# A change to a kernel

A Trainium2 kernel in raw Bass. Each change is traced through the code before it is run; then its result is given, and at the end why.

## The inputs

From the reference program:

~~~python
kernel_name = 'mk_vit_tower_d1_tok_img768_r4_26435b'
~~~

The reference program's inputs, by name, type and shape:

~~~text
x: float32 [16, 3, 96, 96]
L0_tok_W: float32 [768, 192]
L0_tok_b: float32 [192]
L0_tok_positions: float32 [1, 192, 14, 14]
L0_tok_cls_embedding: float32 [1, 1, 192]
L0_attn_w_qkv: float32 [576, 192]
L0_attn_w_proj: float32 [192, 192]
L0_attn_b_proj: float32 [192]
L0_ffn_router_w: float32 [16, 192]
L0_ffn_router_b: float32 [16]
L0_ffn_corr_bias: float32 [16]
L0_ffn_gWg: float32 [16, 192, 96]
L0_ffn_gbg: float32 [16, 96]
L0_ffn_gWu: float32 [16, 192, 96]
L0_ffn_gbu: float32 [16, 96]
L0_ffn_gWd: float32 [16, 96, 192]
L0_ffn_gbd: float32 [16, 192]
L0_ffn_sWg: float32 [192, 192]
L0_ffn_sbg: float32 [192]
L0_ffn_sWu: float32 [192, 192]
L0_ffn_sbu: float32 [192]
L0_ffn_sWd: float32 [192, 192]
L0_ffn_sbd: float32 [192]
~~~

## The kernel

This version passes the check below. Parts that the changes do not touch are left out, as marked.

~~~python
import numpy as np
import concourse.bass as bass
from concourse import mybir
from contextlib import ExitStack
IMAGES, CHANNELS, SIDE, PATCH = 16, 3, 96, 16
GRID = SIDE // PATCH
POS_SIDE = 14
D = 192
TOK = GRID * GRID + 1
T = IMAGES * TOK
TILES = [(t, min(128, T - t)) for t in range(0, T, 128)]
NT = len(TILES)
PATCH_K = CHANNELS * PATCH * PATCH // 128
HEAD, HALF_D = 16, D // 2
SLOT = 64
EVEN = TOK + 1
HALF_T = T // 2
HALF_I = IMAGES // 2
PAIRS = IMAGES // 2
EXPERTS, GROUPS, INNER = 16, 4, 96
PER_GROUP = EXPERTS // GROUPS
TOP_GROUPS, TOP_K, SCALE = 2, 4, 2.5
ROUTED, SHARED = EXPERTS * INNER, 2 * INNER
HID = ROUTED + SHARED
BLOCKS = [(a, min(128, SHARED - a)) for a in range(0, SHARED, 128)]
SHARED_MB = len(BLOCKS)
BLOCKS += [(a, 128) for a in range(SHARED, HID, 128)]
MB = len(BLOCKS)
PARTS = [(0, 2 * 128), (2 * 128, T - 2 * 128)]
PART_MAX = max(n for _, n in PARTS)
EARLY = 5
UNITS = [(m, j) for j in range(2) for m in range(EARLY)] + [(m, j) for m in range(EARLY, MB) for j in range(2)]
NU = len(UNITS)
LN_EPS, L1_EPS, SUM_EPS = 1e-5, 1e-12, 1e-20
XW = 3 * D + EXPERTS
XW_SPLITS = [(0, 2 * D), (2 * D, D + EXPERTS)]
CROWS = 2 * EXPERTS + 1
PAD, TAKEN = -3e38, 3e38
def rows_of(m):
    return BLOCKS[m][1]
_at = 0
COLS = {}
for _name, _n in (("token_is_patch", NT), ("b", D), ("base", NT * D), ("ident", 128), ("blocks", D), ("b_proj", D), ("w_proj", 2 * D), ("router_b", 1), ("corr", EXPERTS),
                  ("before", GROUPS * GROUPS), ("after", GROUPS * GROUPS), ("gate_b", MB), ("up_b", MB)):
    COLS[_name] = (_at, _at + _n)
    _at += _n
BASE_COLS = COLS["base"][0] + 2 * D
FIRST_COLS = COLS["blocks"][0]
SMALL_COLS = _at
CHUNK = 2
CHUNKS = MB // CHUNK
RAW_SLOTS = 3
ROUTE_AT, LAG = 12, 2
WEIGHED = [u for u in range(NU) if UNITS[u][0] < SHARED_MB] + [u for u in range(NU) if UNITS[u][0] >= SHARED_MB]
N_SHARED_UNITS = 2 * SHARED_MB
FIRST_OF, LAST_OF = ([WEIGHED.index(UNITS.index((m, j))) for m in range(MB)] for j in range(2))
BY_POOL = list(range(6, 13))
SCORES_AT, CHOOSE_AT = 7, 10
SPLIT_AHEAD = 4
FIRST_SPLITS = 6
SPLIT_AT = {0: 6, 2: 7}
SPLIT_AT.update({2 * m - SPLIT_AHEAD: m for m in range(8, MB)})
DOWN_SPLITS = 4
def by_vector(u):
    return u + 1 - sum(p <= u for p in BY_POOL)
def steps():
    at, step, w = [], 0, 0
    while w < NU:
        now = []
        while w < NU and len(now) < 2 and WEIGHED[w] <= step - LAG and (w < N_SHARED_UNITS or step >= ROUTE_AT):
            now.append(w)
            w += 1
        at.append(now)
        step += 1
    when = {w: s for s, now in enumerate(at) for w in now}
    down = {}
    for m in range(MB):
        for tiles, w in (((0, 1), FIRST_OF[m]), ((2, 3, 4), LAST_OF[m])) if m == MB - 1 else ((range(NT), LAST_OF[m]),):
            down.setdefault(max(when[w] + 2, ROUTE_AT + m), []).append((m, list(tiles)))
    return at, down
WEIGH_AT, DOWN_AT = steps()
STEPS = max(DOWN_AT) + 1
WEIGH_AT += [[]] * (STEPS - len(WEIGH_AT))
WARMING = 7
MOE_SLOTS = 8
T_SLOTS, S_SLOTS, H_SLOTS, BLOCK_SLOTS = 12, 2, 3, 3
def tower(nc, patches, patch_w_in, small, x_w, moe_w, down_w, down_b, spread, out):
    dt = mybir.dt
    f32, f32r = dt.float32, dt.float32r
    ALU = mybir.AluOpType
    ACT = mybir.ActivationFunctionType
    AX = mybir.AxisListType
    with ExitStack() as ctx:
        def sb(name, shape, t=f32):
            return ctx.enter_context(nc.sbuf_tensor(name, shape, t))
        def sem(name):
            return ctx.enter_context(nc.semaphore(name))
        patch_sb = sb("patch_sb", [128, PATCH_K * (T + D)])
        small_sb = sb("small_sb", [128, SMALL_COLS])
        xw_raw = sb("xw_raw", [128, 2, XW])
        moe_raw = sb("moe_raw", [128, RAW_SLOTS, CHUNK * 512])
        down_raw = patch_sb[:, 0:MB * D].rearrange("p (m d) -> p m d", d=D)
        down_b_raw = sb("down_b_raw", [CROWS, D])
        spread_raw = patch_sb[0:CROWS, MB * D:MB * D + ROUTED]
        xw_hi = sb("xw_hi", [128, 2, XW], f32r)
        xw_lo = sb("xw_lo", [128, 2, XW], f32r)
        moe_hi = sb("moe_hi", [128, MOE_SLOTS, 512], f32r)
        moe_lo = sb("moe_lo", [128, MOE_SLOTS, 512], f32r)
        down_hi = sb("down_hi", [128, MB, D], f32r)
        down_lo = sb("down_lo", [128, MB, D], f32r)
        down_b_hi = sb("down_b_hi", [CROWS, D], f32r)
        down_b_lo = sb("down_b_lo", [CROWS, D], f32r)
        spread_sb = sb("spread_sb", [CROWS, ROUTED], f32r)
        h_tok = sb("h_tok", [128, NT, D])
        h2_tok = sb("h2_tok", [128, NT, D])
        stats = sb("stats", [128, 2, 6])
        mean_var = sb("mean_var", [128, 2 * NT, 2])
        root = sb("root", [128, 2 * NT, 6])
        normed = sb("normed", [128, 3, D])
        split_tok = sb("split_tok", [128, 3, 2 * D], f32r)
        out_tok = sb("out_tok", [128, 2, D])
        x1T = sb("x1T", [128, 3, IMAGES, SLOT], f32r)
        x2T = x1T[:, :, :, :].rearrange("p i m t -> p i (m t)")[:, :, 0:T]
        sums = sb("sums", [HALF_D, 2, 2, 2, HALF_I])
        scale_qk = sb("scale_qk", [HALF_D, 2, 2, HALF_I])
        kv_tok = sb("kv_tok", [128, 4, 2 * D])
        wide = sb("wide", [128, max(IMAGES * D + 2 * T, T_SLOTS * PART_MAX)])
        kv_blocks = wide[0:HALF_D, 0:IMAGES * D].rearrange("p (i d) -> p i d", d=D)
        qT = wide[0:HALF_D, IMAGES * D:IMAGES * D + 2 * T].rearrange("p (m t) -> p m t", t=T)
        idle = wide[:, 0:64].bitcast(dt.bfloat16)
        prod = wide[:, 0:T_SLOTS * PART_MAX].rearrange("p (s t) -> p s t", t=PART_MAX)
        attn_hi = sb("attn_hi", [HALF_D, 2, T], f32r)
        attn_lo = sb("attn_lo", [HALF_D, 2, T], f32r)
        w_proj_hi = sb("w_proj_hi", [HALF_D, 2, D], f32r)
        w_proj_lo = sb("w_proj_lo", [HALF_D, 2, D], f32r)
        scoresT = sb("scoresT", [EXPERTS, T])
        scores = sb("scores", [128, NT, EXPERTS])
        choice = sb("choice", [128, NT, EXPERTS])
        pair_sums = sb("pair_sums", [128, NT * GROUPS, 6])
        group_s = sb("group_s", [128, NT, GROUPS])
        beaten = sb("beaten", [128, 2, NT, GROUPS * GROUPS])
        rank = sb("rank", [128, NT, GROUPS])
        masked = sb("masked", [128, NT, EXPERTS + TOP_K])
        top8 = sb("top8", [128, NT, 8])
        taken8 = sb("taken8", [128, NT, 8])
        marked = sb("marked", [128, NT, EXPERTS + TOP_K])
        weight = sb("weight", [128, NT, EXPERTS])
        w_sum = sb("w_sum", [128, 3, NT])
        combine = sb("combine", [128, NT, EXPERTS])
        combine_split = sb("combine_split", [128, NT, CROWS], f32r)
        combineT = sb("combineT", [CROWS, T], f32r)
        sig_g = sb("sig_g", [128, S_SLOTS, PART_MAX])
        up_b = sb("up_b", [128, 2, PART_MAX])
        hid = xw_raw[:, :, :].rearrange("p i n -> p (i n)")[:, 0:H_SLOTS * PART_MAX].rearrange("p (s t) -> p s t", t=PART_MAX)
        hid_hi = sb("hid_hi", [128, BLOCK_SLOTS, T], f32r)
        hid_lo = sb("hid_lo", [128, BLOCK_SLOTS, T], f32r)
        ps = ctx.enter_context(nc.psum_tensor("ps", [128, 8, 512], f32))
        def col(name):
            a, b = COLS[name]
            return small_sb[:, a:b]
        ident = col("ident")
        base = col("base").rearrange("p (t d) -> p t d", d=D)
        patch_w = patch_sb[:, PATCH_K * T:PATCH_K * (T + D)].rearrange("p (k d) -> p k d", d=D)
        w_proj = col("w_proj").rearrange("p (m d) -> p m d", d=D)
        split_f = split_tok[:, :, :].bitcast(f32)
        combine_split_f = combine_split[:, :, :].bitcast(f32)
        s_patch_0 = [sem(f"s_patch_0_{i}") for i in range(2)]
        s_patch = [sem(f"s_patch{t}") for t in range(NT)]
        s_patch_w = [sem(f"s_patch_w{i}") for i in range(2)]
        s_first, s_second, s_small = sem("s_first"), sem("s_second"), sem("s_small")
        s_xw, s_consts = sem("s_xw"), sem("s_consts")
        s_idle = sem("s_idle")
        s_moe_in = [sem(f"s_moe_in{i}") for i in range(RAW_SLOTS)]
        s_down_in = sem("s_down_in")
        s_moe_hi, s_moe_lo = sem("s_moe_hi"), sem("s_moe_lo")
        s_xw_hi, s_xw_lo = sem("s_xw_hi"), sem("s_xw_lo")
        s_down_hi, s_down_lo = sem("s_down_hi"), sem("s_down_lo")
        s_spread = sem("s_spread")
        s_zero = sem("s_zero")
        s_base = sem("s_base")
        s_embed = sem("s_embed")
        s_var = sem("s_var")
        s_root = sem("s_root")
        s_normed = sem("s_normed")
        s_tok_hi, s_tok_lo = sem("s_tok_hi"), sem("s_tok_lo")
        s_turned = sem("s_turned")
        s_xT = sem("s_xT")
        s_k, s_q = sem("s_k"), sem("s_q")
        s_qk_summed, s_q_copied, s_scale, s_qT = sem("s_qk_summed"), sem("s_q_copied"), sem("s_scale"), sem("s_qT")
        s_w_proj_hi, s_w_proj_lo = sem("s_w_proj_hi"), sem("s_w_proj_lo")
        s_kv, s_kv_tok = sem("s_kv"), sem("s_kv_tok")
        s_outer, s_blocks = sem("s_outer"), sem("s_blocks")
# ... lines 193 to 206 left out
        s_stored = [sem(f"s_stored{i}") for i in range(2)]
        s_dve, s_pool = sem("s_dve"), sem("s_pool")
        block = ctx.enter_context(nc.Block())
        @block.sync
        def _(sp):
            def load_small(a, b, sem_):
                sp.dma_start(small_sb[:, a:b], small[:, a:b]).then_inc(sem_, 16)
            def load_patches(t):
                a, n = TILES[t]
                sp.dma_start(patch_sb[:, PATCH_K * a:PATCH_K * (a + n)],
                             patches[:, PATCH_K * a:PATCH_K * (a + n)]).then_inc(s_patch[t], 16)
            def load_first_patches(i):
                n = PATCH_K // 2 * TILES[0][1]
                sp.dma_start(patch_sb[:, n * i:n * (i + 1)], patches[:, n * i:n * (i + 1)]).then_inc(s_patch_0[i], 16)
            half_w = PATCH_K * D // 2
            def load_patch_w(i):
                sp.dma_start(patch_sb[:, PATCH_K * T + half_w * i:PATCH_K * T + half_w * (i + 1)],
                             patch_w_in[:, half_w * i:half_w * (i + 1)]).then_inc(s_patch_w[i], 16)
            load_patch_w(0)
            load_first_patches(0)
            load_patch_w(1)
            load_first_patches(1)
            load_small(0, BASE_COLS, s_first)
            load_patches(1)
            load_patches(2)
            load_small(BASE_COLS, FIRST_COLS, s_second)
            load_patches(3)
            sp.dma_start(xw_raw[:, :, :], x_w).then_inc(s_xw, 16)
            load_patches(4)
            load_small(FIRST_COLS, SMALL_COLS, s_small)
            for c in range(CHUNKS):
                if c >= RAW_SLOTS:
                    sp.wait_ge(s_moe_hi, CHUNK * (c - RAW_SLOTS + 1))
                    sp.wait_ge(s_moe_lo, CHUNK * (c - RAW_SLOTS + 1))
                a = 512 * CHUNK * c
                sp.dma_start(moe_raw[:, c % RAW_SLOTS, :], moe_w[:, a:a + 512 * CHUNK]).then_inc(s_moe_in[c % RAW_SLOTS], 16)
                if c == RAW_SLOTS - 1:
                    sp.dma_start(down_b_raw[:, :], down_b).then_inc(s_consts, 16)
                    sp.wait_ge(s_embed, NT)
                    sp.dma_start(spread_raw, spread).then_inc(s_consts, 16)
                    sp.dma_start(down_raw, down_w).then_inc(s_down_in, 16)
            for t, (a, n) in enumerate(TILES):
                sp.wait_ge(s_out_tok, t + 1)
                sp.dma_start(out[a:a + n, :], out_tok[0:n, t % 2, :]).then_inc(s_stored[t % 2], 16)
            for i in range(2):
                sp.wait_ge(s_stored[i], 16 * len(range(i, NT, 2)))
# ... lines 253 to 255 left out
        def _(pe):
            def product(o, hi, lo, x, tokens_are_weights=False):
                terms = ((hi[0], 0), (lo[0], 0), (hi[0], 2), (hi[1], 1), (lo[1], 1))
                for i, (w, part) in enumerate(terms):
                    a, b = (x(part), w) if tokens_are_weights else (w, x(part))
                    last = pe.matmul(o, a, b, start=(i == 0), stop=(i == len(terms) - 1))
                return last
            def x_weights(a, b):
                return [xw_hi[:, i, a:b] for i in range(2)], [xw_lo[:, i, a:b] for i in range(2)]
            def embed(t):
                a, n = TILES[t]
                if t >= 1:
                    pe.wait_ge(s_patch[t], 16)
# ... lines 269 to 278 left out
            def turn(t):
                a, n = TILES[t % NT]
                if t == 0:
                    pe.wait_ge(s_second, 16)
# ... lines 283 to 292 left out
            def qk(j):
                pe.wait_ge(s_xT, 3 if j == 0 else NT)
                if j == 0:
                    pe.wait_ge(s_xw_hi, 1)
                    pe.wait_ge(s_xw_lo, 2)
                    pe.wait_ge(s_zero, 1)
                else:
                    pe.wait_ge(s_qk_summed, 4)
# ... lines 301 to 307 left out
            def kv(p):
                if p == 0:
                    pe.wait_ge(s_xw_hi, 2)
                    pe.wait_ge(s_xw_lo, 4)
                    pe.wait_ge(s_h, NT)
                if p == 4:
                    pe.wait_ge(s_xT, NT)
                if p >= 2:
                    pe.wait_ge(s_kv_tok, p - 1)
                product(ps[:, p % 2, 0:2 * D], *x_weights(D, 3 * D),
                        lambda i: x1T[:, i, 2 * p:2 * p + 2, :].rearrange("p m t -> p (m t)"), True).then_inc(s_kv, 1)
# ... lines 319 to 348 left out
            def project(t):
                a, n = TILES[t]
                half = 1 if a + n <= HALF_T else 2
                pe.wait_ge(s_attn_hi, 2 * half)
# ... lines 353 to 365 left out
            def router(j):
                a, n = PARTS[j]
                pe.wait_ge(s_xT, NT + 2 if j == 0 else 2 * NT)
                pe.wait_ge(s_attn_lo, 4)
                product(ps[0:EXPERTS, 7 if j == 0 else 4, 0:n], *x_weights(3 * D, XW),
                        lambda i: x2T[:, i, a:a + n]).then_inc(s_logits, 1)
            def turn_scores():
                pe.wait_ge(s_scoresT, 2)
                for t, (a, n) in enumerate(TILES):
                    last = pe.transpose(ps[0:n, 5, EXPERTS * t:EXPERTS * (t + 1)], scoresT[:, a:a + n],
                                        ident[0:EXPERTS, 0:EXPERTS])
                last.then_inc(s_scores_ps, 1)
            def hidden(u, at, bank, done):
                m, j = UNITS[u]
                a, n = PARTS[j]
                r = rows_of(m)
                at *= r
                hi, lo = moe_hi[:, m % MOE_SLOTS, :], moe_lo[:, m % MOE_SLOTS, :]
                product(ps[0:r, bank + u % 2, 0:n],
                        [hi[:, at:at + r], hi[:, at + r:at + 2 * r]], [lo[:, at:at + r], lo[:, at + r:at + 2 * r]],
                        lambda i: x2T[:, i, a:a + n]).then_inc(done, 1)
# ... lines 387 to 399 left out
            def up(u):
                if u >= 2:
                    if u - 2 in BY_POOL:
                        pe.wait_ge(s_up_copied, BY_POOL.index(u - 2) + 1)
                    else:
                        pe.wait_ge(s_prod, by_vector(u - 2))
                hidden(u, 2, 2, s_up)
            def spread_combine(w):
                m, j = UNITS[WEIGHED[w]]
                if m < SHARED_MB:
                    return
                a, n = PARTS[j]
                pe.wait_ge(s_hid, w)
                c = BLOCKS[m][0] - SHARED
                pe.matmul(ps[:, 7, 0:n], spread_sb[:, c:c + 128], combineT[:, a:a + n],
                          start=True, stop=True).then_inc(s_spread_ps, 1)
            def turn_combine():
                pe.wait_ge(s_combine, 1)
                for t, (a, n) in enumerate(TILES):
                    bank, c = (7, 128 * t) if t < 4 else (6, 0)
                    last = pe.transpose(ps[0:CROWS, bank, c:c + n], combine_split_f[0:n, t, :], ident[0:n, 0:n])
                last.then_inc(s_combine_ps, 1)
            def gather(t):
                return ps[0:TILES[t][1], 4 + t // 2, D * (t % 2):D * (t % 2 + 1)]
            def down_bias():
                pe.wait_ge(s_combineT, 2)
                pe.wait_ge(s_down_hi, 1 + DOWN_SPLITS)
                pe.wait_ge(s_down_lo, 1 + DOWN_SPLITS)
                for t, (a, n) in enumerate(TILES):
                    for i, w in enumerate((down_b_hi, down_b_lo)):
                        pe.matmul(gather(t), combineT[:, a:a + n], w[:, :], start=(i == 0 and t % 2 == 0), stop=False,
                                  skip_group_check=True)
            def down(m, tiles):
                r = rows_of(m)
                upto = LAST_OF[m] if TILES[tiles[-1]][0] >= PARTS[1][0] else FIRST_OF[m]
                pe.wait_ge(s_hid_hi, upto + 1)
                pe.wait_ge(s_hid_lo, upto + 1)
                for t in tiles:
                    a, n = TILES[t]
                    for i, (x, w) in enumerate(((hid_hi, down_hi), (hid_hi, down_lo), (hid_lo, down_hi))):
                        last = pe.matmul(gather(t), x[0:r, m % BLOCK_SLOTS, a:a + n], w[0:r, m, :], start=False,
                                         stop=(m == MB - 1 and i == 2), skip_group_check=True)
                    if m == MB - 1:
                        last.then_inc(s_down, 1)
                if m < MB - 1:
                    last.then_inc(s_block_down, 1)
            pe.wait_ge(s_idle, 1)
            for _ in range(WARMING):
                pe.matmul(ps[:, 7, :], idle, idle.unsqueeze(1).broadcast_to([128, 4, 128]), start=True, stop=True)
            embed(0)
            embed(1)
            embed(2)
            embed(3)
            turn(0)
            embed(4)
            turn(1)
            turn(2)
            qk(0)
            kv(0)
            turn(3)
            kv(1)
            turn(4)
            kv(2)
            outer(0)
            qk(1)
            outer(1)
            kv(3)
            outer(2)
            outer(3)
            kv(4)
            attend(0, 0)
            kv(5)
            outer(4)
            attend(0, 1)
            kv(6)
            kv(7)
            outer(5)
            project(0)
            outer(6)
            project(1)
            outer(7)
            attend(1, 0)
            attend(1, 1)
            turn(5)
            project(2)
            turn(6)
            project(3)
            project(4)
            for step in range(STEPS):
                if step == 2:
                    router(0)
                    turn(7)
                if step == 3:
                    turn(8)
                if step == 4:
                    turn(9)
                if step == 5:
                    router(1)
                if step == 6:
                    turn_scores()
                if step == ROUTE_AT:
                    turn_combine()
                    down_bias()
                    pe.wait_ge(s_spread, 1)
                weigh_now = WEIGH_AT[step]
                for w in weigh_now[:1]:
                    spread_combine(w)
                if step < NU:
                    gate(step)
                for w in weigh_now[1:]:
                    spread_combine(w)
                if step < NU:
                    up(step)
                for m, tiles in DOWN_AT.get(step, []):
                    down(m, tiles)
        @block.scalar
        def _(act):
            def root_of(t):
                n = TILES[t % NT][1]
                act.wait_ge(s_var, t + 1)
                act.activation(root[0:n, t, 1:2], root[0:n, t, 0:1], ACT.Sqrt).then_inc(s_root, 1)
            def high_of(t):
                n = TILES[t % NT][1]
                act.wait_ge(s_normed, t + 1)
                if t >= 3:
                    act.wait_ge(s_turned, t - 2)
                act.activation(split_tok[0:n, t % 3, 0:D], normed[0:n, t % 3, :], ACT.Copy).then_inc(s_tok_hi, 1)
            def take_xT(t):
                a, n = TILES[t % NT]
                act.wait_ge(s_turned, t + 1)
                turned = ps[:, turn_bank[t], 0:384].rearrange("p (i t) -> p i t", i=3)
                if t >= NT:
                    last = act.activation(x2T[:, :, a:a + n], turned[:, :, 0:n], ACT.Copy)
                else:
                    first, end = -(-a // TOK), (a + n) // TOK
                    k = first * TOK - a
                    w = (end - first) * TOK
                    if k:
                        act.activation(x1T[:, :, first - 1, TOK - k:TOK], turned[:, :, 0:k], ACT.Copy)
                    for i in range(3):
                        last = act.activation(x1T[:, i, first:end, 0:TOK],
                                              turned[:, i, k:k + w].rearrange("p (m t) -> p m t", t=TOK), ACT.Copy)
                    if k + w < n:
                        last = act.activation(x1T[:, :, end, 0:n - k - w], turned[:, :, k + w:n], ACT.Copy)
                last.then_inc(s_xT, 1)
            def split_moe(m):
                c = m // CHUNK
                w = 4 * rows_of(m)
                act.wait_ge(s_moe_in[c % RAW_SLOTS], 16 * (c // RAW_SLOTS + 1))
                if m >= MOE_SLOTS:
                    act.wait_ge(s_up, 1 + max(u for u in range(NU) if UNITS[u][0] == m - MOE_SLOTS))
                act.activation(moe_hi[:, m % MOE_SLOTS, 0:w], moe_raw[:, c % RAW_SLOTS, 512 * (m % CHUNK):512 * (m % CHUNK) + w],
                               ACT.Copy).then_inc(s_moe_hi, 1)
            def copy_q(j):
                for m in range(2):
                    act.wait_ge(s_q, 2 * j + m + 1)
                    act.wait_ge(s_qk_summed, 4 * j + m + 3)
                    act.activation(qT[:, m, HALF_T * j:HALF_T * (j + 1)].rearrange("p (i t) -> p i t", t=TOK),
                                   ps[0:HALF_D, 6 + m, 0:HALF_I * EVEN].rearrange("p (i t) -> p i t", t=EVEN)[:, :, 0:TOK],
                                   ACT.Copy).then_inc(s_q_copied, 1)
            def copy_kv(p):
                act.wait_ge(s_kv, p + 1)
                if p >= 4:
                    act.wait_ge(s_outer, p - 3)
                act.activation(kv_tok[:, p % 4, :], ps[:, p % 2, 0:2 * D], ACT.Copy).then_inc(s_kv_tok, 1)
            def high_attn(j, m):
                act.wait_ge(s_attn, 2 * j + m + 1)
                act.activation(attn_hi[:, m, HALF_T * j:HALF_T * (j + 1)], ps[0:HALF_D, 6 + m, 0:HALF_T],
                               ACT.Copy).then_inc(s_attn_hi, 1)
            def split_down(i):
                a, n = MB * i // DOWN_SPLITS, MB * (i + 1) // DOWN_SPLITS
                act.activation(down_hi[:, a:n, :], down_raw[:, a:n, :], ACT.Copy).then_inc(s_down_hi, 1)
            for t in range(NT):
                root_of(t)
                if t >= 1:
                    high_of(t - 1)
                if t == 2:
                    act.wait_ge(s_xw, 16)
                    for c, n in XW_SPLITS:
                        act.activation(xw_hi[:, :, c:c + n], xw_raw[:, :, c:c + n], ACT.Copy).then_inc(s_xw_hi, 1)
                if t >= 2:
                    take_xT(t - 2)
            high_of(4)
            copy_q(0)
            copy_kv(0)
            take_xT(3)
            copy_kv(1)
            take_xT(4)
            copy_kv(2)
            copy_q(1)
            act.wait_ge(s_small, 16)
            act.activation(w_proj_hi[:, :, :], w_proj[0:HALF_D, :, :], ACT.Copy).then_inc(s_w_proj_hi, 1)
            split_moe(0)
            copy_kv(3)
            split_moe(1)
            copy_kv(4)
            split_moe(2)
            split_moe(3)
            high_attn(0, 0)
            copy_kv(5)
            split_moe(4)
            high_attn(0, 1)
            copy_kv(6)
            split_moe(5)
            copy_kv(7)
            act.wait_ge(s_consts, 32)
            act.activation(down_b_hi[:, :], down_b_raw[:, :], ACT.Copy).then_inc(s_down_hi, 1)
            act.wait_ge(s_down_in, 16)
            split_down(0)
            split_down(1)
            root_of(5)
            act.activation(spread_sb[:, :], spread_raw, ACT.Copy).then_inc(s_spread, 1)
            root_of(6)
            high_of(5)
            high_attn(1, 0)
            high_attn(1, 1)
            high_of(6)
            take_xT(5)
            take_xT(6)
            root_of(7)
            split_down(2)
            root_of(8)
            high_of(7)
            split_down(3)
            root_of(9)
            high_of(8)
            def sigmoid(u):
                m, j = UNITS[u]
                n, r = PARTS[j][1], rows_of(m)
                act.wait_ge(s_gate, u + 1)
                if u >= S_SLOTS:
                    act.wait_ge(s_gated, u - S_SLOTS + 1)
                act.activation(sig_g[0:r, u % S_SLOTS, 0:n], ps[0:r, u % 2, 0:n], ACT.Sigmoid,
                               bias=col("gate_b")[0:r, m:m + 1]).then_inc(s_sig, 1)
            def scores_of(j):
                a, n = PARTS[j]
                act.wait_ge(s_logits, j + 1)
                act.activation(scoresT[:, a:a + n], ps[0:EXPERTS, 7 if j == 0 else 4, 0:n], ACT.Sigmoid,
                               bias=col("router_b")[0:EXPERTS, :]).then_inc(s_scoresT, 1)
            def high_hid(w):
                m, j = UNITS[WEIGHED[w]]
                (a, n), r = PARTS[j], rows_of(m)
                act.wait_ge(s_hid, w + 1)
                if m >= BLOCK_SLOTS:
                    act.wait_ge(s_block_down, m - BLOCK_SLOTS + 1)
                act.activation(hid_hi[0:r, m % BLOCK_SLOTS, a:a + n], hid[0:r, w % H_SLOTS, 0:n],
                               ACT.Copy).then_inc(s_hid_hi, 1)
            def copy_up(u):
                m, j = UNITS[u]
                n, r, i = PARTS[j][1], rows_of(m), BY_POOL.index(u)
                act.wait_ge(s_up, u + 1)
                if i >= 2:
                    act.wait_ge(s_prod_pool, i - 1)
                act.activation(up_b[0:r, i % 2, 0:n], ps[0:r, 2 + u % 2, 0:n], ACT.Identity,
                               bias=col("up_b")[0:r, m:m + 1]).then_inc(s_up_copied, 1)
            for step in range(STEPS):
                if step < NU:
                    sigmoid(step)
                    if step in BY_POOL:
                        copy_up(step)
                if step == 0:
                    high_of(9)
                if step == 1:
                    scores_of(0)
                    take_xT(7)
                if step == 2:
                    take_xT(8)
                if step == 3:
                    take_xT(9)
                if step == 4:
                    scores_of(1)
                if step >= 1:
                    for w in WEIGH_AT[step - 1]:
                        high_hid(w)
                if step in SPLIT_AT:
                    split_moe(SPLIT_AT[step])
            for w in WEIGH_AT[STEPS - 1]:
                high_hid(w)
        @block.gpsimd
        def _(pool):
            def low(o, x, hi, done):
                pool.tensor_tensor(o, x, hi.bitcast(f32), ALU.subtract).then_inc(done, 1)
            def split_moe(m):
                c = m // CHUNK
                w = 4 * rows_of(m)
                pool.wait_ge(s_moe_hi, m + 1)
                low(moe_lo[:, m % MOE_SLOTS, 0:w], moe_raw[:, c % RAW_SLOTS, 512 * (m % CHUNK):512 * (m % CHUNK) + w],
                    moe_hi[:, m % MOE_SLOTS, 0:w], s_moe_lo)
            def low_tok(t):
                n = TILES[t % NT][1]
                pool.wait_ge(s_tok_hi, t + 1)
                pool.tensor_tensor(split_tok[0:n, t % 3, D:D + 64], normed[0:n, t % 3, 128:D],
                                   split_f[0:n, t % 3, 128:D], ALU.subtract)
                pool.tensor_tensor(split_tok[0:n, t % 3, D + 64:2 * D], normed[0:n, t % 3, 0:128],
                                   split_f[0:n, t % 3, 0:128], ALU.subtract).then_inc(s_tok_lo, 1)
            def low_down(i):
                a, n = MB * i // DOWN_SPLITS, MB * (i + 1) // DOWN_SPLITS
                pool.wait_ge(s_down_hi, i + 2)
                low(down_lo[:, a:n, :], down_raw[:, a:n, :], down_hi[:, a:n, :], s_down_lo)
            def scale_q(j):
                for m in range(2):
                    q = qT[:, m, HALF_T * j:HALF_T * (j + 1)].rearrange("p (i t) -> p i t", t=TOK)
                    pool.wait_ge(s_q_copied, 2 * j + m + 1)
                    pool.wait_ge(s_scale, j + 1)
                    pool.tensor_tensor(q, q, scale_qk[:, j, m, :].unsqueeze(2).broadcast_to([HALF_D, HALF_I, TOK]),
                                       ALU.mult).then_inc(s_qT, 1)
            links = [0]
            def link(ins):
                links[0] += 1
                ins.then_inc(s_pool, 1)
                pool.wait_ge(s_pool, links[0])
            pool.memset(x1T[:, :, :, TOK:SLOT].bitcast(f32), 0.0)
            pool.memset(scores[:, :, :], 0.0)
            pool.memset(masked[:, :, :], PAD)
            pool.memset(taken8[:, :, :], PAD)
            pool.memset(combine_split[:, :, 2 * EXPERTS:CROWS].bitcast(f32), 1.0).then_inc(s_zero, 1)
            low_tok(0)
            low_tok(1)
            for t in range(2, NT + 1):
                c, n = XW_SPLITS[(t - 2) // 2]
                pool.wait_ge(s_xw_hi, (t - 2) // 2 + 1)
                i = t % 2
                low(xw_lo[:, i, c:c + n], xw_raw[:, i, c:c + n], xw_hi[:, i, c:c + n], s_xw_lo)
                if t < NT:
                    low_tok(t)
            scale_q(0)
            pool.wait_ge(s_small, 16)
            for t, (a, n) in enumerate(TILES):
                pool.wait_ge(s_h, t + 1)
                pool.tensor_tensor(h2_tok[0:n, t, :], h_tok[0:n, t, :], col("b_proj")[0:n, :], ALU.add).then_inc(s_hb, 1)
            scale_q(1)
            pool.wait_ge(s_w_proj_hi, 1)
            low(w_proj_lo[:, :, :], w_proj[0:HALF_D, :, :], w_proj_hi[:, :, :], s_w_proj_lo)
            for m in range(FIRST_SPLITS):
                split_moe(m)
            pool.wait_ge(s_down_hi, 1)
            low(down_b_lo[:, :], down_b_raw[:, :], down_b_hi[:, :], s_down_lo)
            low_down(0)
            low_tok(5)
            low_tok(6)
            low_down(1)
            low_tok(7)
            low_tok(8)
            low_tok(9)
            low_down(2)
            low_down(3)
            def mask_groups():
                pool.wait_ge(s_beaten, 2)
                for i, order in enumerate(("before", "after")):
                    ins = pool.tensor_tensor(beaten[:, i, :, :], beaten[:, i, :, :],
                                             col(order).unsqueeze(1).broadcast_to([128, NT, GROUPS * GROUPS]), ALU.mult)
                link(ins)
                link(pool.tensor_tensor(beaten[:, 0, :, :], beaten[:, 0, :, :], beaten[:, 1, :, :], ALU.add))
                by = beaten[:, 0, :, :].rearrange("p t (g o) -> p (t g) o", o=GROUPS)
                link(pool.tensor_tensor(by[:, :, 0:2], by[:, :, 0:2], by[:, :, 2:4], ALU.add))
                link(pool.tensor_tensor(rank[:, :, :].rearrange("p t g -> p (t g)").unsqueeze(2),
                                        by[:, :, 0:1], by[:, :, 1:2], ALU.add))
                link(pool.tensor_scalar(rank[:, :, :], rank[:, :, :], TOP_GROUPS - 0.5, None, ALU.is_lt))
                g = rank[:, :, :].unsqueeze(3).broadcast_to([128, NT, GROUPS, PER_GROUP])
                link(pool.tensor_tensor(choice[:, :, :].rearrange("p t (g e) -> p t g e", e=PER_GROUP),
                                        choice[:, :, :].rearrange("p t (g e) -> p t g e", e=PER_GROUP), g, ALU.mult))
                pool.tensor_scalar(masked[:, :, 0:EXPERTS], choice[:, :, :], 0.0, None, ALU.add).then_inc(s_masked, 1)
            for step in range(STEPS):
                if step == SCORES_AT:
                    mask_groups()
                if step in BY_POOL:
                    i = BY_POOL.index(step)
                    m, j = UNITS[step]
                    n, r = PARTS[j][1], rows_of(m)
                    p = prod[0:r, step % T_SLOTS, 0:n]
                    pool.wait_ge(s_gated, step + 1)
                    pool.wait_ge(s_up_copied, i + 1)
                    pool.tensor_tensor(p, p, up_b[0:r, i % 2, 0:n], ALU.mult).then_inc(s_prod_pool, 1)
                for w in WEIGH_AT[step]:
                    m, j = UNITS[WEIGHED[w]]
                    (a, n), r = PARTS[j], rows_of(m)
                    pool.wait_ge(s_hid_hi, w + 1)
                    low(hid_lo[0:r, m % BLOCK_SLOTS, a:a + n], hid[0:r, w % H_SLOTS, 0:n],
                        hid_hi[0:r, m % BLOCK_SLOTS, a:a + n], s_hid_lo)
                if step in SPLIT_AT:
                    split_moe(SPLIT_AT[step])
        @block.vector
        def _(dve):
            links = [0]
            def mark(ins):
                links[0] += 1
                ins.then_inc(s_dve, 1)
                return links[0]
            def link(ins):
                dve.wait_ge(s_dve, mark(ins))
            def layer_norm(tiles, first, h, between=None):
                for i in range(len(tiles) + 1):
                    new = first + tiles[i] if i < len(tiles) else None
                    old = first + tiles[i - 1] if 1 <= i <= len(tiles) else None
                    if new is not None:
                        t, n = new, TILES[new % NT][1]
                        row, s_row = h(t % NT)
                    if old is not None:
                        o, k = old, TILES[old % NT][1]
                        v, r, g, y = (root[0:k, o, c:c + 1] for c in (0, 1, 2, 3))
                        dve.wait_ge(s_root, o + 1)
                        g_at = mark(dve.reciprocal(g, r))
                    if new is not None:
                        dve.wait_ge(*s_row)
                        a = mark(dve.bn_stats(stats[0:n, t % 2, :], row))
                    if old is not None:
                        dve.wait_ge(s_dve, g_at)
                        y_at = mark(dve.scalar_tensor_tensor(out=y, in0=g, scalar=v, in1=g, op0=ALU.mult, op1=ALU.mult))
                    if new is not None:
                        dve.wait_ge(s_dve, a)
                        a = mark(dve.bn_aggr(mean_var[0:n, t, :], stats[0:n, t % 2, :]))
                    if old is not None:
                        dve.wait_ge(s_dve, y_at)
                        c_at = mark(dve.tensor_scalar(root[0:k, o, 4:5], y, -0.5, 1.5, ALU.mult, ALU.add))
                    if new is not None:
                        dve.wait_ge(s_dve, a)
                        dve.tensor_scalar(root[0:n, t, 0:1], mean_var[0:n, t, 1:2], LN_EPS, None, ALU.add).then_inc(s_var, 1)
                    if old is not None:
                        dve.wait_ge(s_dve, c_at)
                        y_at = mark(dve.tensor_tensor(root[0:k, o, 5:6], root[0:k, o, 4:5], g, ALU.mult))
                    if old is not None:
                        if o >= 3:
                            dve.wait_ge(s_tok_lo, o - 2)
                        dve.wait_ge(s_dve, y_at)
                        hrow = (h_tok if first == 0 else h2_tok)[0:k, o % NT, :]
                        dve.tensor_scalar(normed[0:k, o % 3, :], hrow, mean_var[0:k, o, 0:1], root[0:k, o, 5:6],
                                          ALU.subtract, ALU.mult).then_inc(s_normed, 1)
                    if between:
                        between(i)
            def base_of(t):
                n = TILES[t][1]
                dve.wait_ge(s_first if t < 2 else s_second, 16)
                dve.scalar_tensor_tensor(out=base[0:n, t, :], in0=col("b")[0:n, :],
                                         scalar=col("token_is_patch")[0:n, t:t + 1], in1=base[0:n, t, :],
                                         op0=ALU.mult, op1=ALU.add).then_inc(s_base, 1)
            def base_between(i):
                if i + 2 < NT:
                    base_of(i + 2)
            def embedded(t):
                n = TILES[t][1]
                dve.wait_ge(s_embed, t + 1)
                dve.wait_ge(s_base, t + 1)
                dve.tensor_tensor(h_tok[0:n, t, :], ps[0:n, t % 2, 0:D], base[0:n, t, :], ALU.add).then_inc(s_h, 1)
                return h_tok[0:n, t, :], (s_h, t + 1)
            def attended(t):
                n = TILES[t][1]
                dve.wait_ge(s_proj, t + 1)
                dve.wait_ge(s_hb, t + 1)
                dve.tensor_tensor(h2_tok[0:n, t, :], ps[0:n, proj_bank[t], 0:D], h2_tok[0:n, t, :],
                                  ALU.add).then_inc(s_h2, 1)
                return h2_tok[0:n, t, :], (s_h2, t + 1)
            def qk_sums(j):
                for kind, ready, bank in ((0, s_k, 4), (1, s_q, 6)):
                    for m in range(2):
                        dve.wait_ge(ready, 2 * j + m + 1)
                        dve.tensor_reduce(sums[:, j, kind, m, :],
                                          ps[0:HALF_D, bank + m, 0:HALF_I * EVEN]
                                          .rearrange("p (i t) -> p i t", t=EVEN)[:, :, 0:TOK],
                                          AX.X, ALU.add, apply_absolute_value=True).then_inc(s_qk_summed, 1)
            def qk_scale(j):
                dve.wait_ge(s_qk_summed, 4 * (j + 1))
                link(dve.tensor_scalar(sums[:, j, :, :, :], sums[:, j, :, :, :], L1_EPS, None, ALU.max))
                link(dve.reciprocal(sums[:, j, :, :, :], sums[:, j, :, :, :]))
                dve.tensor_tensor(scale_qk[:, j, :, :], sums[:, j, 0, :, :], sums[:, j, 1, :, :],
                                  ALU.mult).then_inc(s_scale, 1)
            def mask(p):
                dve.wait_ge(s_outer, p + 1)
                b = 2 + 2 * (p % 2)
                dve.tensor_tensor(kv_blocks[:, 2 * p:2 * p + 2, :], ps[0:HALF_D, b:b + 2, 0:D],
                                  col("blocks")[0:HALF_D, :].unsqueeze(1).broadcast_to([HALF_D, 2, D]),
                                  ALU.mult).then_inc(s_blocks, 1)
            def low_attn(j, m):
                tok = slice(HALF_T * j, HALF_T * (j + 1))
                dve.wait_ge(s_attn_hi, 2 * j + m + 1)
                dve.tensor_tensor(attn_lo[:, m, tok], ps[0:HALF_D, 6 + m, 0:HALF_T],
                                  attn_hi[:, m, tok].bitcast(f32), ALU.subtract).then_inc(s_attn_lo, 1)
            dve.memset(idle, 0.0).then_inc(s_idle, 1)
            base_of(0)
            base_of(1)
            layer_norm(range(NT), 0, embedded, base_between)
            qk_sums(0)
            qk_scale(0)
            dve.wait_ge(s_small, 16)
# ... lines 883 to 892 left out
            def low_between(i):
                if i == 0:
                    mask(6)
                    mask(7)
                if i == 1:
                    low_attn(1, 0)
# ... lines 899 to 901 left out
            def gated(u):
                m, j = UNITS[u]
                n, r = PARTS[j][1], rows_of(m)
                dve.wait_ge(s_gate, u + 1)
                dve.wait_ge(s_sig, u + 1)
                dve.scalar_tensor_tensor(out=prod[0:r, u % T_SLOTS, 0:n], in0=ps[0:r, u % 2, 0:n],
                                         scalar=col("gate_b")[0:r, m:m + 1], in1=sig_g[0:r, u % S_SLOTS, 0:n],
                                         op0=ALU.add, op1=ALU.mult).then_inc(s_gated, 1)
            def times_up(u):
                m, j = UNITS[u]
                n, r = PARTS[j][1], rows_of(m)
                dve.wait_ge(s_up, u + 1)
                dve.wait_ge(s_gated, u + 1)
                dve.scalar_tensor_tensor(out=prod[0:r, u % T_SLOTS, 0:n], in0=ps[0:r, 2 + u % 2, 0:n],
                                         scalar=col("up_b")[0:r, m:m + 1], in1=prod[0:r, u % T_SLOTS, 0:n],
                                         op0=ALU.add, op1=ALU.mult).then_inc(s_prod, 1)
# ... lines 918 to 933 left out
            def take_scores():
                dve.wait_ge(s_zero, 1)
                dve.wait_ge(s_scores_ps, 1)
                full = NT - 1
                n = TILES[full][1]
                dve.tensor_copy(scores[:, 0:full, :],
                                ps[:, 5, 0:EXPERTS * full].rearrange("p (t e) -> p t e", e=EXPERTS)).then_inc(s_scores, 1)
                dve.tensor_copy(scores[0:n, full, :], ps[0:n, 5, EXPERTS * full:EXPERTS * NT]).then_inc(s_scores, 1)
                dve.wait_ge(s_scores, 2)
                link(dve.tensor_tensor(choice[:, :, :], scores[:, :, :],
                                       col("corr").unsqueeze(1).broadcast_to([128, NT, EXPERTS]), ALU.add))
            def group_scores():
                c = choice[:, :, :].rearrange("p t (g e) -> p (t g) e", e=PER_GROUP)
                dve.tensor_tensor(pair_sums[:, :, 0:2], c[:, :, 0:2], c[:, :, 2:4], ALU.add)
                dve.tensor_tensor(pair_sums[:, :, 2:4], c[:, :, 0:4:2], c[:, :, 1:4:2], ALU.add)
                dve.tensor_tensor(pair_sums[:, :, 4:5], c[:, :, 0:1], c[:, :, 3:4], ALU.add)
                link(dve.tensor_tensor(pair_sums[:, :, 5:6], c[:, :, 1:2], c[:, :, 2:3], ALU.add))
                link(dve.tensor_reduce(group_s[:, :, :], pair_sums[:, :, :], AX.X, ALU.max))
            def compare_groups():
                for i, op in enumerate((ALU.is_ge, ALU.is_gt)):
                    out4 = beaten[:, i, :, :].rearrange("p t (g o) -> p t g o", o=GROUPS)
                    dve.tensor_tensor(out4, group_s[:, :, :].unsqueeze(2).broadcast_to([128, NT, GROUPS, GROUPS]),
                                      group_s[:, :, :].unsqueeze(3).broadcast_to([128, NT, GROUPS, GROUPS]),
                                      op).then_inc(s_beaten, 1)
            def expert_choice():
                dve.wait_ge(s_masked, 1)
                for t in range(NT):
                    ins = dve.max(top8[:, t, :], masked[:, t, 0:EXPERTS])
                link(ins)
                link(dve.tensor_copy(taken8[:, :, 0:TOP_K], top8[:, :, 0:TOP_K]))
                for t in range(NT):
                    ins = dve.match_replace(marked[:, t, :], taken8[:, t, :], masked[:, t, :], TAKEN)
                link(ins)
            def combine_weights():
                link(dve.scalar_tensor_tensor(out=weight[:, :, :], in0=marked[:, :, 0:EXPERTS], scalar=TAKEN,
                                              in1=scores[:, :, :], op0=ALU.is_equal, op1=ALU.mult))
                link(dve.tensor_reduce(w_sum[:, 0, :], weight[:, :, :], AX.X, ALU.add))
                link(dve.tensor_scalar(w_sum[:, 1, :], w_sum[:, 0, :], SUM_EPS, None, ALU.add))
                link(dve.reciprocal(w_sum[:, 2, :], w_sum[:, 1, :]))
                link(dve.scalar_tensor_tensor(out=combine[:, :, :], in0=weight[:, :, :], scalar=SCALE,
                                              in1=w_sum[:, 2, :].unsqueeze(2).broadcast_to([128, NT, EXPERTS]),
                                              op0=ALU.mult, op1=ALU.mult))
                link(dve.tensor_copy(combine_split[:, :, 0:EXPERTS], combine[:, :, :]))
                dve.tensor_tensor(combine_split[:, :, EXPERTS:2 * EXPERTS], combine[:, :, :],
                                  combine_split_f[:, :, 0:EXPERTS], ALU.subtract).then_inc(s_combine, 1)
            def take_combine():
                dve.wait_ge(s_combine_ps, 1)
                dve.tensor_copy(combineT[:, 0:512], ps[0:CROWS, 7, 0:512]).then_inc(s_combineT, 1)
                dve.tensor_copy(combineT[:, 512:T], ps[0:CROWS, 6, 0:T - 512]).then_inc(s_combineT, 1)
            for step in range(STEPS):
# ... lines 984 to 1000 left out
                if step < NU and step not in BY_POOL:
                    times_up(step)
            for t, (a, n) in enumerate(TILES):
                dve.wait_ge(s_down, min(NT, t // 2 * 2 + 2))
                if t >= 2:
# ... lines 1006 to 1008 left out
def kernel(**inputs):
# ... lines 1010 to 1013 left out
    def rows128(a):
        k = -(-a.shape[0] // 128)
        full = np.zeros((k * 128, a.shape[1]), f)
        full[:a.shape[0]] = a
        return full.reshape(k, 128, -1).transpose(1, 0, 2)
    def blocks128(shared, routed):
        return np.concatenate([rows128(shared), rows128(routed)], axis=1)
# ... lines 1021 to 1023 left out
    cols = rows128(cols.reshape(-1, T))
    patches = np.concatenate([cols[:, :, a:a + n].reshape(128, -1) for a, n in TILES], axis=1)
    near = np.arange(GRID) * POS_SIDE // GRID
    pos = g["tok_positions"][0][:, near][:, :, near].reshape(D, -1).T
    base = np.concatenate([g["tok_cls_embedding"].reshape(1, D), pos])
    small = np.zeros((128, SMALL_COLS), f)
    def put(name, a, rows=128):
        lo, hi = COLS[name]
        small[:rows, lo:hi] = a
# ... lines 1033 to 1035 left out
    put("base", rows128(np.tile(base, (IMAGES, 1))).reshape(128, -1))
    patch_w = rows128(g["tok_W"]).reshape(128, -1)
    heads = np.arange(HALF_D) // HEAD
    put("blocks", np.tile((heads[:, None] == heads).astype(f), (1, 2)), HALF_D)
# ... lines 1040 to 1048 left out
    def x_side(w):
        return np.stack([w[:128], np.concatenate([w[128:], w[128:]])], axis=1)
# ... lines 1051 to 1063 left out
    for name, a in (("patches", patches), ("patch_w", patch_w), ("small", small), ("x_w", x_w), ("moe_w", moe_w), ("down_w", down_w),
# ... lines 1065 to 1067 left out
        args.append(nc.dram_tensor(f"in_{name}", a.shape, mybir.dt.from_np(a.dtype), kind="ExternalInput").ap())
    args.append(nc.dram_tensor("out_tokens", (T, D), mybir.dt.float32, kind="ExternalOutput").ap())
# ... lines 1070 to 1073 left out
~~~

## The check

Each version is built for the chip and then run in the instruction-level simulator with its race detector on. The run must end, and the outputs must be finite and agree with the reference within bounds. A version can fail by a data race, a semaphore race, a deadlock, NaN or inf, wrong values, a read of memory that it has not written, or a refusal by the build. The simulator fills memory that was never written with NaN and refuses most reads of bytes that still belong to an earlier tile.

## Change 1, to the kernel above

~~~diff
--- before.py
+++ after.py
@@ -113,6 +113,7 @@
         spread_sb = sb("spread_sb", [CROWS, ROUTED], f32r)
         h_tok = sb("h_tok", [128, NT, D])
         h2_tok = sb("h2_tok", [128, NT, D])
+        half_power = sb("half_power", [128, 1])
         stats = sb("stats", [128, 2, 6])
         mean_var = sb("mean_var", [128, 2 * NT, 2])
         root = sb("root", [128, 2 * NT, 6])
@@ -514,10 +515,6 @@
                     down(m, tiles)
         @block.scalar
         def _(act):
-            def root_of(t):
-                n = TILES[t % NT][1]
-                act.wait_ge(s_var, t + 1)
-                act.activation(root[0:n, t, 1:2], root[0:n, t, 0:1], ACT.Sqrt).then_inc(s_root, 1)
             def high_of(t):
                 n = TILES[t % NT][1]
                 act.wait_ge(s_normed, t + 1)
@@ -570,7 +567,6 @@
                 a, n = MB * i // DOWN_SPLITS, MB * (i + 1) // DOWN_SPLITS
                 act.activation(down_hi[:, a:n, :], down_raw[:, a:n, :], ACT.Copy).then_inc(s_down_hi, 1)
             for t in range(NT):
-                root_of(t)
                 if t >= 1:
                     high_of(t - 1)
                 if t == 2:
@@ -607,21 +603,16 @@
             act.wait_ge(s_down_in, 16)
             split_down(0)
             split_down(1)
-            root_of(5)
             act.activation(spread_sb[:, :], spread_raw, ACT.Copy).then_inc(s_spread, 1)
-            root_of(6)
             high_of(5)
             high_attn(1, 0)
             high_attn(1, 1)
             high_of(6)
             take_xT(5)
             take_xT(6)
-            root_of(7)
             split_down(2)
-            root_of(8)
             high_of(7)
             split_down(3)
-            root_of(9)
             high_of(8)
             def sigmoid(u):
                 m, j = UNITS[u]
@@ -685,6 +676,10 @@
                 pool.wait_ge(s_moe_hi, m + 1)
                 low(moe_lo[:, m % MOE_SLOTS, 0:w], moe_raw[:, c % RAW_SLOTS, 512 * (m % CHUNK):512 * (m % CHUNK) + w],
                     moe_hi[:, m % MOE_SLOTS, 0:w], s_moe_lo)
+            def root_of(t):
+                n = TILES[t % NT][1]
+                pool.wait_ge(s_var, t + 1)
+                pool.tensor_tensor(root[0:n, t, 1:2], root[0:n, t, 0:1], half_power[0:n, :], ALU.pow).then_inc(s_root, 1)
             def low_tok(t):
                 n = TILES[t % NT][1]
                 pool.wait_ge(s_tok_hi, t + 1)
@@ -709,16 +704,23 @@
                 ins.then_inc(s_pool, 1)
                 pool.wait_ge(s_pool, links[0])
             pool.memset(x1T[:, :, :, TOK:SLOT].bitcast(f32), 0.0)
+            pool.memset(half_power[:, :], -0.5)
             pool.memset(scores[:, :, :], 0.0)
             pool.memset(masked[:, :, :], PAD)
             pool.memset(taken8[:, :, :], PAD)
             pool.memset(combine_split[:, :, 2 * EXPERTS:CROWS].bitcast(f32), 1.0).then_inc(s_zero, 1)
+            pool.wait_ge(s_zero, 1)
+            root_of(0)
+            root_of(1)
             low_tok(0)
+            root_of(2)
             low_tok(1)
             for t in range(2, NT + 1):
                 c, n = XW_SPLITS[(t - 2) // 2]
                 pool.wait_ge(s_xw_hi, (t - 2) // 2 + 1)
                 i = t % 2
+                if t + 1 < NT:
+                    root_of(t + 1)
                 low(xw_lo[:, i, c:c + n], xw_raw[:, i, c:c + n], xw_hi[:, i, c:c + n], s_xw_lo)
                 if t < NT:
                     low_tok(t)
@@ -735,10 +737,15 @@
             pool.wait_ge(s_down_hi, 1)
             low(down_b_lo[:, :], down_b_raw[:, :], down_b_hi[:, :], s_down_lo)
             low_down(0)
+            root_of(5)
+            root_of(6)
             low_tok(5)
             low_tok(6)
             low_down(1)
+            root_of(7)
+            root_of(8)
             low_tok(7)
+            root_of(9)
             low_tok(8)
             low_tok(9)
             low_down(2)
@@ -796,14 +803,12 @@
                         row, s_row = h(t % NT)
                     if old is not None:
                         o, k = old, TILES[old % NT][1]
-                        v, r, g, y = (root[0:k, o, c:c + 1] for c in (0, 1, 2, 3))
-                        dve.wait_ge(s_root, o + 1)
-                        g_at = mark(dve.reciprocal(g, r))
+                        v, g, y = (root[0:k, o, c:c + 1] for c in (0, 1, 3))
                     if new is not None:
                         dve.wait_ge(*s_row)
                         a = mark(dve.bn_stats(stats[0:n, t % 2, :], row))
                     if old is not None:
-                        dve.wait_ge(s_dve, g_at)
+                        dve.wait_ge(s_root, o + 1)
                         y_at = mark(dve.scalar_tensor_tensor(out=y, in0=g, scalar=v, in1=g, op0=ALU.mult, op1=ALU.mult))
                     if new is not None:
                         dve.wait_ge(s_dve, a)
~~~

### Trace

1. Hunks in order.
 - New `half_power` [128, 1], f32.
 - ACT's `root_of` definition removed, with its calls for tiles 0 to 4 (in the loop) and 5 to 9.
 - Pool gets `root_of`: waits `s_var`, writes `root[.., 1:2]` from `root[.., 0:1]` and `half_power` by `ALU.pow`, increments `s_root`.
 - Pool gets a memset of `half_power` to -0.5, a wait on `s_zero`, and calls for 0, 1, 2 and, in the loop, `t + 1`.
 - Pool gets calls for 5 to 9 among `low_down` and `low_tok`.
 - In `layer_norm` the reciprocal and its wait on `g_at` go; `g` becomes column 1; the `s_root` wait moves after `bn_stats`.

2. Space. Total bytes per partition before the change, with T=592, MB=14, PART_MAX=336:
 - `patch_sb` 18816, `small_sb` 2130·4=8520, `xw_raw` 4736, `moe_raw` 12288, `down_b_raw` 768: 45128.
 - xw hi/lo 9472, moe hi/lo 32768, down hi/lo 21504, down_b hi/lo 1536, `spread_sb` 6144: 116552.
 - `h_tok` and `h2_tok` 7680, stats group 368, `normed` 2304, `split_tok` 4608, `out_tok` 1536, `x1T` 12288: 145336.
 - sums and scale 384, `kv_tok` 6144, `wide` 4256·4=17024, attn 9472, w_proj 3072, `scoresT` 2368: 183800.
 - Routing tensors 4400, `combineT` 2368, `sig_g` and `up_b` 5376, hid hi/lo 14208: 210152.
 The usable space is about 208 KiB, leaving about 2,700. The new tensor takes 4 bytes, or 32 if rounded up, so it fits.

3. Operand legality. `pool.tensor_tensor(root[0:n, t, 1:2], root[0:n, t, 0:1], half_power[0:n, :], ALU.pow)` has three SBUF operands of n rows and one f32 element, all from partition 0. GpSimd may not touch PSUM, and none of these is there. Whether the engine accepts `pow` is something the Trainium skill does not say; it remains the residual build risk. Shapes and dtypes agree.

4. Is `half_power` written before it is read? `pool.memset(half_power[:, :], -0.5)` precedes the memset that carries `.then_inc(s_zero, 1)`, and `pool.wait_ge(s_zero, 1)` stands before `root_of(0)`. The skill's GPSIMD page warns that one core may start the next instruction while others finish; it also says that core k serves its own 16 partitions. Both memset and pow use the same partition in the same core, and the wait follows completion of the last memset in that FIFO. Only one increment of `s_zero` is printed, so its meaning does not change for PE or DVE.

5. Values. Formerly column 1 held sqrt(v), and column 2 its reciprocal g. Now column 1 holds v^-0.5 directly. `v, g, y = (... for c in (0, 1, 3))` takes g from column 1. Then y = g·v·g is about 1, column 4 = 1.5 - 0.5y, and column 5 = column 4·g, one Newton refinement. With LN_EPS added, v is positive, so pow gives a finite number. Column 2 is no longer read.

6. DVE ordering after the lost wait. Reading `v` needs DVE's own write of column 0: that write increments `s_var`, Pool waits on it, and DVE then waits `s_root, o + 1`. Reading `g` is covered by the same wait. `mark` still counts each remaining linked instruction, so `a`, `y_at` and `c_at` are consistent. In trip 0 no old tile exists; in the last trip only the old branch runs, starting at the `s_root` wait. `mean_var[o]` was waited through `a` in the previous trip.

7. Can the first norm deadlock? Pool order: root 0, 1, low 0, root 2, low 1, then (`s_xw_hi` 1) root 3, xw_lo, low 2, then root 4, xw_lo, low 3, then xw_lo, low 4, xw_lo.
 - Trip 0 gives `s_var` 1; root 0 runs. Trip 1 needs `s_root` 1, gives `s_var` 2; root 1 runs.
 - low 0 needs `s_tok_hi` 1, from normed 0 in trip 1. Trip 2 needs `s_root` 2, gives `s_var` 3.
 - low 1 needs normed 1, made in trip 2. ACT at t=2 runs `high_of(1)`, then the xw copies, so `s_xw_hi` arrives before `take_xT(0)`.
 - Trip 3 needs `s_root` 3 and gives `s_var` 4, releasing root 3. Trip 4 needs `s_root` 4 and gives `s_var` 5, releasing root 4. Its normed 3 wants `s_tok_lo` 1.
 The last trip wants `s_root` 5 and `s_tok_lo` 2, both available.

8. Does the delayed second `xw_lo` trap PE? `qk(0)` wants `s_xw_lo` 2, behind root 4, which needs tile 4's embedding. PE issues `embed(4)` before `qk(0)`. `turn(0)` before it needs token splits of tile 0 only, by its place in the pipeline. The inner lines of `turn` and `embed` are partly left out; the printed order shows no cycle.

9. Second norm. Pool runs low_down 0, root 5, root 6, low 5, low 6, low_down 1, root 7, root 8, low 7, root 9, low 8, low 9.
 - `low_down(0)` needs ACT's `split_down(0)`, which precedes any second-norm wait on ACT.
 - Root 5 follows project 0. Root 6 needs `s_var` 7, from the trip that consumes root 5 and projects tile 1; neither needs low 5.
 - low 5 needs `high_of(5)`, from normed 5 in that trip. low 6 needs normed 6, in a trip that uses root 6 and perhaps projection 2. PE's `turn(5)` precedes `project(2)` and needs low 5, which has run.
 - Root 7 follows that trip; root 8 needs projection 3, behind `turn(6)`, which needs low 6: already issued earlier.
 - low 7 needs normed 7, so root 7, done. Root 9 needs projection 4 and root 8; low 8 needs root 8; low 9 needs root 9 and ACT's `high_of(9)` at step 0, behind gate 0, which uses tiles 5 and 6.
 The layer_norm calls here (lines 883 to 892, 899 to 901) are left out; the dependencies hold for one call or for split ones.

10. What went with ACT's removed waits? `high_of(t)` still waits `s_normed`, which follows `s_var` for that tile. `spread_sb` copying is guarded by `s_consts` 32, and `split_down` by `s_down_in`. `take_xT` overwrites x1T bytes only after `s_turned`. None relied on `s_var` alone.

11. Semaphore sharing. `s_root` now has only Pool as its producer and `s_var` only DVE; both count in tile order, since Pool calls `root_of` as 0 through 9. Pool's `root` column is separate from the columns DVE writes for other tiles.

12. Weighing. No race, cycle or uninitialised read emerged. The riskiest new access is Pool's read of `half_power`, closed by `pool.wait_ge(s_zero, 1)`, together with DVE's read of column 1, closed by `dve.wait_ge(s_root, o + 1)`. The remaining doubt is acceptance of `pow` by the build, then the unseen lines. The forecast is a pass.

Verdict before the run: it passes the check (chance of passing: 86 in 100).

### Result

The version passed the check.

## Why change 1 passed

A near version failed with a data race:

~~~text
RaceCondition: Single-core race (core 0)
READ(half_power) without proper synchronization with prior op WRITE(half_power) which is Pool instruction #10, but this READ is only synchronized with Pool instructions through #4.
Prior Instruction I-1515 :  PL Memset out=[dt.float32@half_power_set:[[1, 128], [1, 1]]] mode=Const constant=3204448256 
Current Instruction I-1517 :  PL TensorTensor wait:S[s_var]>=1 out=[dt.float32@root_set+1:[[60, 128], [1, 1]]] in=[dt.float32@root_set:[[60, 128], [1, 1]], dt.float32@half_power_set:[[1, 128], [1, 1]]] op=AluOpType.pow  update:S[s_root]++1
~~~

From that version to this one:

~~~diff
--- before.py
+++ after.py
@@ -705,9 +705,10 @@
                 pool.wait_ge(s_pool, links[0])
             pool.memset(x1T[:, :, :, TOK:SLOT].bitcast(f32), 0.0)
+            pool.memset(half_power[:, :], -0.5)
             pool.memset(scores[:, :, :], 0.0)
             pool.memset(masked[:, :, :], PAD)
             pool.memset(taken8[:, :, :], PAD)
             pool.memset(combine_split[:, :, 2 * EXPERTS:CROWS].bitcast(f32), 1.0).then_inc(s_zero, 1)
-            pool.memset(half_power[:, :], -0.5)
+            pool.wait_ge(s_zero, 1)
             root_of(0)
             root_of(1)
@@ -803,12 +804,10 @@
                     if old is not None:
                         o, k = old, TILES[old % NT][1]
-                        v, r, g, y = (root[0:k, o, c:c + 1] for c in (0, 1, 2, 3))
-                        dve.wait_ge(s_root, o + 1)
-                        g_at = mark(dve.reciprocal(g, r))
+                        v, g, y = (root[0:k, o, c:c + 1] for c in (0, 1, 3))
                     if new is not None:
                         dve.wait_ge(*s_row)
                         a = mark(dve.bn_stats(stats[0:n, t % 2, :], row))
                     if old is not None:
-                        dve.wait_ge(s_dve, g_at)
+                        dve.wait_ge(s_root, o + 1)
                         y_at = mark(dve.scalar_tensor_tensor(out=y, in0=g, scalar=v, in1=g, op0=ALU.mult, op1=ALU.mult))
                     if new is not None:
~~~

The riskiest point is the first `root_of` on Pool. It reads `half_power`, which Pool itself fills with `pool.memset(half_power[:, :], -0.5)`. Queue order does not satisfy the race detector here. The read needs a wait that covers the write.

In this version the memset stands before the `combine_split` memset that carries `.then_inc(s_zero, 1)`. `pool.wait_ge(s_zero, 1)` then stands before `root_of(0)`. The wait is met only after that last memset completes, and the detector accepted this as also covering the earlier `half_power` write on the same queue.

In the near version the memset came after the increment and had no increment of its own, and no wait that covers it followed. The message names exactly this pair: the Memset I-1515 with constant 3204448256 (the bits of -0.5) and the TensorTensor I-1517 with `op=AluOpType.pow`. I-1517 waits only on `S[s_var]>=1`, and its read was synchronized with Pool instructions through #4, short of the write at #10. The deciding rule: a Pool read of bytes that an earlier Pool instruction wrote needs a wait that covers that write, or an explicit drain, between the two.

DVE's use of `root` column 1 is held by `dve.wait_ge(s_root, o + 1)` before `scalar_tensor_tensor`.

On a chip. No chip run of this version is shown, and a pass in the simulator leaves that open.

The trace in hindsight. The forecast was right. Step 4 decided it: it places the `half_power` memset ahead of the `s_zero` increment and the wait ahead of `root_of(0)`, the ordering whose absence the near version was refused for. The byte sums of step 2 recount to 210152, and the semaphore trips of steps 7 and 9 recount as written.

The pass settles the doubt of step 3: the build accepts `ALU.pow` on Pool with these operands, and its results stay within the check's bounds in the simulator. The absence of a deadlock in steps 8 and 9, which partly rested on left-out lines of `turn`, `embed` and `project`, is also confirmed for this run.

To carry over. When a constant tile is added for a Pool instruction to read, check that its memset carries, or comes before a Pool compute instruction that carries, an increment that Pool waits on, directly or through a chain of other engines' waits and increments, ahead of the first read, or that an explicit drain stands between; a memset placed after the last such increment, with no drain before the read, is not covered, even on the same queue.
